# A change to a kernel

A Trainium2 kernel in Tile for eight cores. Each change is traced through the code before it is run; then its result is given, and at the end why.

## The inputs

From the reference program:

~~~python
kernel_name = 'mk_recurrent_d1_jaxref_r8_79795c'
~~~

The reference program's inputs, by name, type and shape, before any split over the cores:

~~~text
L0_attn_X: bfloat16 [8, 512, 128]
L0_attn_W_KQV: bfloat16 [384, 128]
L0_attn_W_O: bfloat16 [128, 128]
L0_ffn_norm_scale: bfloat16 [128]
L0_ffn_gate_w: bfloat16 [128, 8]
L0_ffn_gate_b: bfloat16 [8]
L0_ffn_mlp1_w: bfloat16 [8, 128, 512]
L0_ffn_mlp1_b: bfloat16 [8, 512]
L0_ffn_mlp2_w: bfloat16 [8, 256, 128]
L0_ffn_mlp2_b: bfloat16 [8, 128]
~~~

## The kernel

This version passes the check below.

~~~python
from contextlib import ExitStack
import numpy as np
import ml_dtypes
import concourse.bass as bass
from concourse import libnrt, mybir
BF = mybir.dt.bfloat16
F32 = mybir.dt.float32
ACT = mybir.ActivationFunctionType
ALU = mybir.AluOpType
ENG = mybir.EngineType
NH, DH, S, D, E = 16, 8, 512, 128, 8
ALPHA, LIMIT = 1.702, 7.0
SILU_CAP = ALPHA * LIMIT / (1.0 + float(np.exp(-ALPHA * LIMIT)))
def input_shard_spec():
    return {"L0_attn_X": (("core_a", "core_b", "hbm"), None, None)}
def _tables():
    bf = ml_dtypes.bfloat16
    p = np.arange(128)
    inv = 1.0 / 10000.0 ** (2.0 * ((p % DH) // 2) / DH)
    ang = inv[:, None] * np.arange(S)[None, :]
    sgn = np.where(p % 2 == 0, -1.0, 1.0)[:, None]
    rot = np.concatenate([np.cos(ang), sgn * np.sin(ang)], axis=1).astype(bf)
    qpos = (2 * np.arange(64)[None, :] + np.arange(2)[:, None]).reshape(1, 128)
    causal = np.where(qpos < p[:, None], -1e30, 0.0)
    idm = np.concatenate([np.eye(128), causal], axis=1).astype(bf)
    iota = np.tile(np.arange(8, dtype=np.float32), (128, 1))
    hm = ((p[:, None] // DH) % 4 == np.arange(4)[None, :]).astype(np.float32)
    return rot, idm, np.concatenate([iota, hm], axis=1).astype(np.float32)
def bview(t, offset, dims):
    a = t[:] if not isinstance(t, bass.AP) else t
    return bass.AP(a.tensor, a.offset + offset, [list(a.ap[0])] + [list(d) for d in dims])
def kernel(tc, ins, outs):
    nc = tc.nc
    X = ins["L0_attn_X"]
    out = outs[0]
    rot_np, idm_np, io_np = _tables()
    rot_d = nc.inline_tensor(rot_np, name="tab_rot")
    idm_d = nc.inline_tensor(idm_np, name="tab_idm")
    io_d = nc.inline_tensor(io_np, name="tab_io")
    wt_d = nc.dram_tensor("wt_scratch", [8, S], BF)
    with (
        tc.sbuf_pool(name="sb", bufs=1) as sb,
        tc.sbuf_pool(name="wk", bufs=3) as wk,
        tc.psum_pool(name="ps", bufs=2) as ps,
        ExitStack() as late,
        tc.manual_schedule(engines={ENG.PE, ENG.Activation, ENG.DVE, ENG.Pool}),
    ):
        x = sb.tile([128, 4, D], BF, name="x")
        nc.sync.dma_start(out=x[:].rearrange("p (h j) d -> p h (j d)", h=2),
                          in_=X[0].rearrange("(h p j) d -> p h (j d)", h=2, j=2))
        idt = sb.tile([128, 256], BF, name="idt")
        nc.scalar.dma_start(out=idt[:], in_=idm_d[:, :])
        ident = idt[:, 0:128]
        nsc = sb.tile([128, 1], BF, name="nsc")
        nc.gpsimd.dma_start(out=nsc[:], in_=ins["L0_ffn_norm_scale"][:].unsqueeze(1))
        gw = sb.tile([128, E], BF, name="gw")
        nc.gpsimd.dma_start(out=gw[:], in_=ins["L0_ffn_gate_w"][:, :])
        b1 = sb.tile([128, E, 4], BF, name="b1")
        nc.gpsimd.dma_start(out=b1[:], in_=ins["L0_ffn_mlp1_b"][:, :].rearrange("e (p k) -> p e k", k=4))
        gb = sb.tile([128, E], BF, name="gb")
        nc.gpsimd.dma_start(out=gb[:], in_=ins["L0_ffn_gate_b"][:].partition_broadcast(128))
        io = sb.tile([128, 12], F32, name="io")
        nc.gpsimd.dma_start(out=io[:], in_=io_d[:, :])
        b2r = sb.tile([8, D], BF, name="b2r")
        nc.gpsimd.dma_start(out=b2r[:], in_=ins["L0_ffn_mlp2_b"][:, :])
        w1 = sb.tile([128, E, 512], BF, name="w1")
        def load_w1(e0, e1):
            nc.sync.dma_start(out=w1[:, e0:e1, :], in_=ins["L0_ffn_mlp1_w"][e0:e1].rearrange("e d f -> d e f"))
        wkqv = sb.tile([128, 3, D], BF, name="wkqv")
        nc.sync.dma_start(out=wkqv[:], in_=ins["L0_attn_W_KQV"][:, :].rearrange("(c e) d -> e c d", e=128))
        load_w1(0, 2)
        wo = sb.tile([128, D], BF, name="wo")
        nc.sync.dma_start(out=wo[:], in_=ins["L0_attn_W_O"][:, :])
        rot = sb.tile([128, 2 * S], BF, name="rot")
        nc.sync.dma_start(out=rot[:], in_=rot_d[:, :])
        C, Sn = rot[:, 0:S], rot[:, S:2 * S]
        load_w1(2, 5)
        load_w1(5, 8)
        w2 = sb.tile([128, E, 2, D], BF, name="w2")
        nc.sync.dma_start(out=w2[:], in_=ins["L0_ffn_mlp2_w"][:, :, :].rearrange("e (p c) d -> p e c d", c=2))
        warm = sb.tile([128, 1], F32, name="warm")
        nc.vector.memset(warm[:], 1.0)
        nc.scalar.activation(warm[:], warm[:], ACT.Sqrt)
        every = sb.tile([128, 2, 8, 2 * D], BF, name="every")
        nc.vector.memset(every[:], 0.0)
        wpad = sb.tile([128, 4, 128], BF, name="wpad")
        nc.gpsimd.memset(wpad[:], 0.0)
        NPZ = 4
        pzs = []
        for i in range(NPZ):
            pz = sb.tile([128, 4, 256], BF, name=f"pz{i}")
            nc.gpsimd.memset(pz[:, :, 0:64], 0.0)
            pzs.append(pz)
        b2p = sb.tile([128, D], BF, name="b2p")
        nc.gpsimd.memset(b2p[:], 0.0)
        st = sb.tile([128, 4, 6], F32, name="st")
        mv = sb.tile([128, 4, 2], F32, name="mv")
        for t in range(4):
            nc.vector.bn_stats(st[:, t, :], x[:, t, :])
        for t in range(4):
            nc.vector.bn_aggr(mv[:, t, :], st[:, t, :])
        mean, var = mv[:, :, 0], mv[:, :, 1]
        ve = sb.tile([128, 2, 4], F32, name="ve")
        s8 = sb.tile([128, 2, 4], F32, name="s8")
        r8 = sb.tile([128, 2, 4], F32, name="r8")
        r12 = sb.tile([128, 4], F32, name="r12")
        nm1 = sb.tile([128, 4], F32, name="nm1")
        nc.vector.tensor_scalar(ve[:, 0, :], var, 1e-5, None, ALU.add)
        nc.vector.reciprocal(r12[:], ve[:, 0, :])
        nc.vector.tensor_tensor(ve[:, 1, :], var, r12[:], ALU.mult)
        nc.vector.tensor_scalar(ve[:, 1, :], ve[:, 1, :], 1e-5, None, ALU.add)
        nc.scalar.activation(s8[:], ve[:], ACT.Sqrt)
        nc.scalar.activation(warm[:], warm[:], ACT.Silu)
        ns32 = sb.tile([128, 1], F32, name="ns32")
        nc.scalar.copy(ns32[:], nsc[:])
        nc.vector.reciprocal(r8[:], s8[:])
        r1 = r8[:, 0, :]
        nc.vector.tensor_tensor(r12[:], r1, r8[:, 1, :], ALU.mult)
        nc.vector.scalar_tensor_tensor(nm1[:], mean, -1.0, r1, ALU.mult, ALU.mult)
        xn = sb.tile([128, 4, D], BF, name="xn")
        zt = sb.tile([128, 4, D], BF, name="zt")
        for t in range(4):
            nc.vector.tensor_scalar(zt[:, t, :], x[:, t, :], mv[:, t, 0:1], r12[:, t:t + 1], ALU.subtract, ALU.mult)
        for t in range(4):
            nc.scalar.activation(xn[:, t, :], x[:, t, :], ACT.Identity, scale=r1[:, t:t + 1], bias=nm1[:, t:t + 1])
        b1g = sb.tile([128, E, 2], F32, name="b1g")
        b1l = sb.tile([128, E, 2], F32, name="b1l")
        b1v = b1[:].rearrange("p e (c two) -> p e c two", two=2)
        nc.scalar.mul(b1g[:], b1v[:, :, :, 0], ALPHA)
        tT = sb.tile([128, S], BF, name="tT")
        xnT = sb.tile([128, S], BF, name="xnT")
        wT = sb.tile([128, 6, 128], BF, name="wT")
        wTp = sb.tile([128, S], BF, name="wTp")
        wB = sb.tile([128, E, S], BF, name="wB")
        sl = sb.tile([128, E, 2, S], BF, name="sl")
        kr = sb.tile([128, S], BF, name="kr")
        qr = sb.tile([128, S], BF, name="qr")
        vx = sb.tile([128, 4, NH, DH + 1], BF, name="vx")
        qm = sb.tile([128, 4, S], BF, name="qm")
        kmh = sb.tile([128, 4, S], BF, name="kmh")
        def w1s(e, c, lin):
            return bview(w1, e * 512 + 2 * c + lin, [[4, 128]])
        def silu_gate(e):
            g = ps.tile([128, 2, S], F32, tag="s", name="g")
            for c in range(2):
                nc.tensor.matmul(g[:, c, :], lhsT=w1s(e, c, 0), rhs=tT[:], start=True, stop=True)
            for c in range(2):
                nc.scalar.activation(sl[:, e, c, :], g[:, c, :], ACT.Silu, scale=ALPHA, bias=b1g[:, e, c:c + 1])
        with tc.psum_pool(name="pm", bufs=4) as pm:
            def mtile(shape, dt=F32):
                return pm.tile(shape, dt, tag="m", name="m")
            pt = mtile([128, 4, 128], BF)
            for c in range(3):
                nc.tensor.transpose(pt[:, c, :], wkqv[:, c, :], ident)
            nc.tensor.transpose(pt[:, 3, :], wo[:], ident)
            nc.vector.tensor_copy(wT[:, 0:4, :], pt[:])
            for c in range(2):
                sw = wT[:, 4 + c, :].rearrange("p (i two) -> p i two", two=2)
                src = wT[:, c, :].rearrange("p (i two) -> p i two", two=2)
                nc.gpsimd.tensor_copy(sw[:, :, 0], src[:, :, 1])
                nc.gpsimd.tensor_copy(sw[:, :, 1], src[:, :, 0])
            nc.gpsimd.tensor_scalar(b1l[:], b1v[:, :, :, 1], 1.0, None, ALU.add)
            nc.gpsimd.memset(vx[:], 1.0)
            nc.gpsimd.memset(qm[:], 0.0)
            nc.gpsimd.tensor_scalar(b2p[0:8, :], b2r[:], ALPHA, None, ALU.mult)
            pt = mtile([128, S], BF)
            for t in range(4):
                nc.tensor.transpose(pt[:, t * 128:(t + 1) * 128], zt[:, t, :], ident)
            nc.vector.tensor_scalar(tT[:], pt[:], ns32[:], None, ALU.mult)
            lg_p = mtile([128, 4, E])
            for t in range(4):
                nc.tensor.matmul(lg_p[:, t, :], lhsT=tT[:, t * 128:(t + 1) * 128], rhs=gw[:], start=True, stop=True)
            silu_gate(0)
            lg = sb.tile([128, 4, E], F32, name="lg")
            nc.vector.tensor_tensor(lg[:], lg_p[:], gb[:].unsqueeze(1).to_broadcast([128, 4, E]), ALU.add)
            mx = sb.tile([128, 4, 8], F32, name="mx")
            mi = sb.tile([128, 4, 8], mybir.dt.uint32, name="mi")
            mif = sb.tile([128, 4, 8], F32, name="mif")
            for t in range(4):
                nc.vector.max(mx[:, t, :], lg[:, t, :])
            for t in range(4):
                nc.vector.max_index(mi[:, t, :], mx[:, t, :], lg[:, t, :])
            dv = sb.tile([128, 4], F32, name="dv")
            pk = sb.tile([128, 2, 4], F32, name="pk")
            nc.vector.tensor_tensor(dv[:], mx[:, :, 0], mx[:, :, 1], ALU.subtract)
            nc.vector.tensor_copy(mif[:], mi[:])
            th = sb.tile([128, 4], F32, name="th")
            nc.scalar.activation(th[:], dv[:], ACT.Tanh, scale=0.5)
            pt = mtile([128, S])
            for t in range(4):
                nc.tensor.matmul(bview(pt, (t // 2) * 256 + t % 2, [[2, 128]]), lhsT=xn[:, t, :], rhs=ident,
                                 start=True, stop=True, skip_group_check=True)
            nc.vector.tensor_copy(xnT[:], pt[:])
            silu_gate(1)
            iob = io[:, 0:8].unsqueeze(1).to_broadcast([128, 4, 8])
            eqs = [sb.tile([128, 4, 8], F32, name=f"eq{k}") for k in range(2)]
            for k in range(2):
                nc.vector.tensor_tensor(eqs[k][:], iob, mif[:, :, k:k + 1].to_broadcast([128, 4, 8]), ALU.is_equal)
            for k in range(2):
                nc.vector.tensor_scalar(pk[:, k, :], th[:], (0.5 - k) / ALPHA, 0.5 / ALPHA, ALU.mult, ALU.add)
            for k in range(2):
                nc.vector.tensor_tensor(eqs[k][:], eqs[k][:], pk[:, k, :].unsqueeze(2).to_broadcast([128, 4, 8]), ALU.mult)
            nc.vector.tensor_tensor(wpad[:, :, 0:8], eqs[0][:], eqs[1][:], ALU.add)
            def rot_mm(ci):
                p1 = mtile([128, S])
                nc.tensor.matmul(p1[:], lhsT=wT[:, ci, :], rhs=xnT[:], start=True, stop=True)
                p2 = mtile([128, S])
                nc.tensor.matmul(p2[:], lhsT=wT[:, 4 + ci, :], rhs=xnT[:], start=True, stop=True)
                return p1, p2
            def rot_mul(ps12):
                t1 = wk.tile([128, S], BF, name="rp1")
                nc.vector.tensor_tensor(t1[:], ps12[0][:], C, ALU.mult)
                t2 = wk.tile([128, S], BF, name="rp2")
                nc.vector.tensor_tensor(t2[:], ps12[1][:], Sn, ALU.mult)
                return t1, t2
            def kmask(eng, j):
                eng.tensor_scalar(kmh[:, j, :], kr[:], io[:, 8 + j:9 + j], None, ALU.mult)
            kps = rot_mm(0)
            silu_gate(2)
            kt = rot_mul(kps)
            nc.vector.tensor_tensor(kr[:], kt[0][:], kt[1][:], ALU.add)
            pt = mtile([128, S], BF)
            for t in range(4):
                nc.tensor.transpose(pt[:, t * 128:(t + 1) * 128], wpad[:, t, :], ident)
            nc.vector.tensor_copy(wTp[:], pt[:])
            nc.sync.dma_start(out=wt_d[:, :], in_=wTp[0:8, :])
            nc.sync.dma_start(out=wB[:, 0:2, :], in_=wt_d[0:2, :].partition_broadcast(128))
            nc.sync.dma_start(out=wB[:, 2:8, :], in_=wt_d[2:8, :].partition_broadcast(128))
            qps = rot_mm(1)
            pv = mtile([128, 4, D])
            for t in range(4):
                nc.tensor.matmul(pv[:, t, :], lhsT=xnT[:, t * 128:(t + 1) * 128], rhs=wT[:, 2, :], start=True, stop=True)
            silu_gate(3)
            kmask(nc.gpsimd, 2)
            kmask(nc.gpsimd, 3)
            qt = rot_mul(qps)
            nc.vector.tensor_tensor(qr[:], qt[0][:], qt[1][:], ALU.add)
            kmask(nc.vector, 0)
            kmask(nc.vector, 1)
            for g in range(4):
                eng = nc.vector if g < 2 else nc.gpsimd
                eng.tensor_copy(qm[32 * g:32 * g + 32, g, :], qr[32 * g:32 * g + 32, :])
            nc.vector.tensor_copy(vx[:, :, :, 0:DH], pv[:].rearrange("p t (h d) -> p t h d", d=DH))
        pl = late.enter_context(tc.psum_pool(name="pl", bufs=2, reuse_waits="tile"))
        py = late.enter_context(tc.psum_pool(name="py", bufs=1, reuse_waits="tile"))
        y_p = py.tile([128, 4, D], F32, tag="y", name="y_p")
        mine = sb.tile([128, 4, D], BF, name="mine")
        att = sb.tile([128, 4, D], BF, name="att")
        gate = sb.tile([128, 4, D], F32, name="gate")
        z = sb.tile([128, 4, D], F32, name="z")
        tz = sb.tile([128, 4, D], F32, name="tz")
        rsc = float(DH) ** -0.5
        lcs, scs, acts, pbs, sps, ops = {}, {}, {}, {}, {}, {}
        def ltile(shape, dt=F32):
            return pl.tile(shape, dt, tag="l", name="l")
        def lin(e):
            lc = wk.tile([128, 2, S], BF, name="lc")
            for c in range(2):
                l = ltile([128, S])
                nc.tensor.matmul(l[:], lhsT=w1s(e, c, 1), rhs=tT[:], start=True, stop=True)
                nc.vector.tensor_tensor(lc[:, c, :], l[:], b1l[:, e, c:c + 1].to_broadcast([128, S]), ALU.add)
            nc.vector.tensor_scalar(lc[:], lc[:], LIMIT + 1.0, 1.0 - LIMIT, ALU.min, ALU.max)
            lcs[e] = lc
        def glu(e):
            sc = wk.tile([128, 2, S], BF, name="sc")
            nc.vector.tensor_scalar(sc[:], sl[:, e], SILU_CAP, None, ALU.min)
            nc.vector.tensor_tensor(sc[:], sc[:], wB[:, e, :].unsqueeze(1).to_broadcast([128, 2, S]), ALU.mult)
            scs[e] = sc
        def product(e, eng):
            act = wk.tile([128, 2, S], BF, name="act")
            eng.tensor_tensor(act[:], lcs[e][:], scs[e][:], ALU.mult)
            acts[e] = act
        def second(e):
            act = acts[e]
            for t in (2, 3, 0, 1):
                for c in range(2):
                    nc.tensor.matmul(y_p[:, t, :], lhsT=act[:, c, t * 128:(t + 1) * 128], rhs=w2[:, e, c, :],
                                     start=(e == 0 and t == 2 and c == 0), stop=(e == E - 1 and c == 1),
                                     skip_group_check=True)
        def second_bias():
            for t in range(4):
                nc.tensor.matmul(y_p[:, t, :], lhsT=wTp[:, t * 128:(t + 1) * 128], rhs=b2p[:], start=False, stop=False,
                                 skip_group_check=True)
        def ffn_gate(half):
            r = slice(2 * half, 2 * half + 2)
            nc.vector.tensor_tensor(z[:, r, :], y_p[:, r, :], xn[:, r, :], ALU.add)
            nc.scalar.activation(tz[:, r, :], z[:, r, :], ACT.Tanh, scale=0.5)
        def ffn_gate2(half):
            r = slice(2 * half, 2 * half + 2)
            nc.vector.scalar_tensor_tensor(gate[:, r, :], tz[:, r, :], 1.0, z[:, r, :], ALU.add, ALU.mult)
        def heads(u):
            j, g = u // 2, 2 * (u % 2)
            return (4 * g + j, 4 * g + 4 + j)
        def scores(u, half, diag, mask_on_pe):
            sp = ps.tile([128, 2, S], F32, tag="s", name="sp")
            def mm(hh, h, kb, p0, n, off, jst, start):
                nc.tensor.matmul(bview(sp, hh * S + off, [[jst, 2], [1, n]]),
                                 lhsT=kmh[:, h % 4, kb * 128:(kb + 1) * 128],
                                 rhs=bview(qm, (h // 4) * S + 256 * half + 2 * p0, [[1, 2], [2, n]]),
                                 start=start, stop=True, skip_group_check=True)
            for hh, h in enumerate(heads(u)):
                if diag:
                    mm(hh, h, 2 * half, 0, 128, 128, 256, True)
                    mm(hh, h, 2 * half + 1, 64, 64, 64, 256, False)
                    if mask_on_pe:
                        nc.tensor.matmul(bview(sp, hh * S + 64, [[64, 2], [256, 2], [1, 64]]), lhsT=ident,
                                         rhs=bview(idt, 128, [[0, 2], [64, 2], [1, 64]]),
                                         start=False, stop=True, skip_group_check=True)
                else:
                    mm(hh, h, 0, 0, 128, 0, 128, True)
                    mm(hh, h, 1, 0, 128, 256, 128, False)
            if diag:
                pb = pzs[npz[0] % NPZ]
                npz[0] += 1
                nc.scalar.activation(pb[:, :, 64:256], bview(sp, 64, [[256, 4], [1, 192]]), ACT.Exp, scale=rsc)
            else:
                pb = wk.tile([128, 2, S], BF, name="pb", bufs=4)
                nc.scalar.activation(pb[:], sp[:], ACT.Exp, scale=rsc)
            pbs[u, half, diag] = pb
        npz = [0]
        def pool_mask(u, half):
            v = bview(pbs[u, half, True], 64, [[512, 2], [256, 2], [64, 2], [1, 64]])
            nc.gpsimd.affine_select(out=v, in_=v, pattern=[[0, 2], [1, 2], [0, 2], [2, 64]], base=0,
                                    channel_multiplier=-1, compare_op=ALU.is_ge, fill=0.0)
        def values(u, half, diag, first, last):
            if first:
                ops[half] = py.tile([128, 2, NH, DH + 1], F32, tag="o", name="o_p")
            o_p, pb = ops[half], pbs[u, half, diag]
            for hh, h in enumerate(heads(u)):
                st = first and hh == 0
                for j in range(2):
                    if diag:
                        blocks = [(2 * half, 256 * j + 128), (2 * half + 1, 256 * j)]
                    else:
                        blocks = [(0, 128 * j), (1, 256 + 128 * j)]
                    for i, (kb, off) in enumerate(blocks):
                        nc.tensor.matmul(o_p[:, j, h, :], lhsT=bview(pb, hh * S + off, [[1, 128]]),
                                         rhs=vx[:, kb, h, :], start=st, stop=last and i == 1,
                                         skip_group_check=True)
                        st = False
        sums = {}
        def out_norm(half):
            o_p = ops[half]
            rc = wk.tile([128, 2, NH], F32, name="rc")
            nc.vector.reciprocal(rc[:], o_p[:, :, :, DH])
            a = att[:, 2 * half:2 * half + 2, :].rearrange("p t (h d) -> p t h d", d=DH)
            for t in range(2):
                nc.vector.tensor_tensor(a[:, t], o_p[:, t, :, 0:DH],
                                        rc[:, t, :].unsqueeze(2).to_broadcast([128, NH, DH]), ALU.mult)
        def out_proj(half):
            at_p = ltile([128, 2, 128], BF)
            for t in range(2):
                nc.tensor.transpose(at_p[:, t, :], att[:, 2 * half + t, :], ident)
            aT = wk.tile([128, 2, 128], BF, name="aT")
            nc.vector.tensor_copy(aT[:], at_p[:])
            s_p = ltile([128, 2, D])
            for t in range(2):
                nc.tensor.matmul(s_p[:, t, :], lhsT=aT[:, t, :], rhs=wT[:, 3, :], start=True, stop=True)
            sums[half] = s_p
        def out_gate(half):
            r = slice(2 * half, 2 * half + 2)
            sg = wk.tile([128, 2, D], F32, name="sg")
            nc.vector.tensor_tensor(sg[:], sums[half][:], gate[:, r, :], ALU.mult)
            nc.vector.scalar_tensor_tensor(mine[:, r, :], sg[:], 0.5, x[:, r, :], ALU.mult, ALU.add)
        ev = []
        def at(t, fn, *a):
            ev.append((t, len(ev), fn, a))
        T0 = 13.0
        for e in range(4, E):
            at(9.6 + 1.15 * (e - 3), silu_gate, e)
        for e in range(E):
            d = T0 + 0.4 + 2.5 * e
            at(d, lin, e)
            at(d + 1.5, glu, e)
            on_dve = e in (0, 7)
            at(d + 2.45, product, e, nc.vector if on_dve else nc.gpsimd)
            at(d + (3.4 if on_dve else 5.4), second, e)
        at(20, second_bias)
        units = []
        for u in range(8):
            units += [(u, 1, True, 0.70), (u, 1, False, 0.905)]
        units += [(u, 0, True, 0.70) for u in range(8)]
        t = 17.6
        for i, (u, half, diag, dur) in enumerate(units):
            at(t - 0.9, scores, u, half, diag, half == 0)
            if half == 1 and diag:
                at(t + dur, pool_mask, u, half)
            first = (half == 1 and i == 0) or (half == 0 and u == 0)
            last = half == 0 or not diag
            at(t + dur + (0.9 if half == 1 and diag else 0.3), values, u, half, diag, first, last)
            t += dur
            if i == 15:
                at(t + 0.5, out_norm, 1)
                at(t + 2.5, out_proj, 1)
        t_att = t + 0.6
        t_moe = T0 + 0.4 + 2.5 * 7 + 3.4 + 0.4
        at(t_moe, ffn_gate, 1)
        at(t_moe + 0.01, ffn_gate, 0)
        at(t_moe + 0.9, ffn_gate2, 1)
        at(t_moe + 1.0, out_gate, 1)
        at(t_moe + 1.5, ffn_gate2, 0)
        at(t_att, out_norm, 0)
        at(t_att + 0.01, out_proj, 0)
        at(t_att + 1.2, out_gate, 0)
        for _, _, fn, a in sorted(ev, key=lambda r: r[:2]):
            fn(*a)
        outv = out[:, :, :].rearrange("b (h p j) d -> p h b (j d)", h=2, j=2)
        with tc.collective(replica_groups=[list(range(8))], shared_outs=[every[:]], sems=2) as cc:
            for half in (1, 0):
                sem = cc.sems[half]
                part = mine[:, 2 * half:2 * half + 2, :].rearrange("p j d -> p (j d)")
                for arm in tc.SwitchCoreId([ENG.Pool], n=128):
                    rank = arm.logical % 8
                    phys = [libnrt.logical_to_physical_core_id(arm.logical - rank + r, 0) for r in range(8)]
                    masks = [libnrt.get_dma_mask_from_physical(p, phys[0]) for p in phys]
                    if rank:
                        cc.remote_dma(every[:, half, rank, :], part, remote_sem=sem,
                                      pid=phys[0] % 8, routing_id=arm.pa.rid, dma_engine_mask=masks[rank])
                    else:
                        cc.wait_entry_barrier(synchronizes=[])
                        cc.wait_inc(sem, sum(bin(m).count("1") for m in masks[1:]), acquire=[every[:, half, 1:8, :]])
                nc.sync.dma_start(out=outv[:, half, 0, :], in_=part)
                nc.sync.dma_start(out=outv[:, half, 1:8, :], in_=every[:, half, 1:8, :])
~~~

## The check

Each version is built for the chip and then run in the instruction-level simulator with its race detector on. The run must end, and the outputs must be finite and agree with the reference within bounds. A version can fail by a data race, a semaphore race, a deadlock, NaN or inf, wrong values, a read of memory that it has not written, or a refusal by the build. The simulator fills memory that was never written with NaN and refuses most reads of bytes that still belong to an earlier tile. Tile gives a tile its slot at its first write; tiles of one tag take their slots in the order in which the code first writes them, while other ready work may be reordered; a deadlock over slots is found when the kernel is built. The race detector takes semaphore waits and drains, with what follows from them, as order. Queue order serves between TensorE's matmuls and transposes, except in the row-tile case below; on another engine it does not order a compute instruction's write after an earlier compute instruction's read, whatever the distance. It also counts as data races, when nothing orders them, two engines on one PSUM bank and 32-partition quadrant, reads included; two matmuls from different row tiles of one tiling mode into one bank and quadrant; and two Pool instructions in which different Q7 cores both read or both write the same 16 partitions, the cores being counted from each operand's start partition. A wait on an engine's compute instruction covers its earlier compute instructions. Most reads of SBUF or PSUM bytes last written under another tensor's name are refused, padding included.

## Change 1, to the kernel above

~~~diff
--- before.py
+++ after.py
@@ -81,11 +81,13 @@
         warm = sb.tile([128, 1], F32, name="warm")
         nc.vector.memset(warm[:], 1.0)
         nc.scalar.activation(warm[:], warm[:], ACT.Sqrt)
+        dummy = sb.tile([128, S], BF, name="dummy")
+        nc.vector.memset(dummy[:], 0.0)
         every = sb.tile([128, 2, 8, 2 * D], BF, name="every")
         nc.vector.memset(every[:], 0.0)
         wpad = sb.tile([128, 4, 128], BF, name="wpad")
         nc.gpsimd.memset(wpad[:], 0.0)
-        NPZ = 4
+        NPZ = 6
         pzs = []
         for i in range(NPZ):
             pz = sb.tile([128, 4, 256], BF, name=f"pz{i}")
@@ -149,6 +151,9 @@
         with tc.psum_pool(name="pm", bufs=4) as pm:
             def mtile(shape, dt=F32):
                 return pm.tile(shape, dt, tag="m", name="m")
+            pt = mtile([128, S])
+            for _ in range(10):
+                nc.tensor.matmul(pt[:], lhsT=dummy[:, 0:128], rhs=dummy[:], start=True, stop=True)
             pt = mtile([128, 4, 128], BF)
             for c in range(3):
                 nc.tensor.transpose(pt[:, c, :], wkqv[:, c, :], ident)
@@ -171,6 +176,7 @@
             for t in range(4):
                 nc.tensor.matmul(lg_p[:, t, :], lhsT=tT[:, t * 128:(t + 1) * 128], rhs=gw[:], start=True, stop=True)
             silu_gate(0)
+            silu_gate(1)
             lg = sb.tile([128, 4, E], F32, name="lg")
             nc.vector.tensor_tensor(lg[:], lg_p[:], gb[:].unsqueeze(1).to_broadcast([128, 4, E]), ALU.add)
             mx = sb.tile([128, 4, 8], F32, name="mx")
@@ -191,7 +197,6 @@
                 nc.tensor.matmul(bview(pt, (t // 2) * 256 + t % 2, [[2, 128]]), lhsT=xn[:, t, :], rhs=ident,
                                  start=True, stop=True, skip_group_check=True)
             nc.vector.tensor_copy(xnT[:], pt[:])
-            silu_gate(1)
             iob = io[:, 0:8].unsqueeze(1).to_broadcast([128, 4, 8])
             eqs = [sb.tile([128, 4, 8], F32, name=f"eq{k}") for k in range(2)]
             for k in range(2):
@@ -259,11 +264,12 @@
                 l = ltile([128, S])
                 nc.tensor.matmul(l[:], lhsT=w1s(e, c, 1), rhs=tT[:], start=True, stop=True)
                 nc.vector.tensor_tensor(lc[:, c, :], l[:], b1l[:, e, c:c + 1].to_broadcast([128, S]), ALU.add)
-            nc.vector.tensor_scalar(lc[:], lc[:], LIMIT + 1.0, 1.0 - LIMIT, ALU.min, ALU.max)
             lcs[e] = lc
         def glu(e):
+            lc = lcs[e]
             sc = wk.tile([128, 2, S], BF, name="sc")
             nc.vector.tensor_scalar(sc[:], sl[:, e], SILU_CAP, None, ALU.min)
+            nc.vector.tensor_scalar(lc[:], lc[:], LIMIT + 1.0, 1.0 - LIMIT, ALU.min, ALU.max)
             nc.vector.tensor_tensor(sc[:], sc[:], wB[:, e, :].unsqueeze(1).to_broadcast([128, 2, S]), ALU.mult)
             scs[e] = sc
         def product(e, eng):
@@ -365,35 +371,35 @@
         ev = []
         def at(t, fn, *a):
             ev.append((t, len(ev), fn, a))
-        T0 = 13.0
+        T0 = 14.6
         for e in range(4, E):
-            at(9.6 + 1.15 * (e - 3), silu_gate, e)
+            at(11.0 + 1.15 * (e - 3), silu_gate, e)
         for e in range(E):
-            d = T0 + 0.4 + 2.5 * e
+            d = T0 + 2.5 * e
             at(d, lin, e)
-            at(d + 1.5, glu, e)
+            at(d + 1.2, glu, e)
             on_dve = e in (0, 7)
             at(d + 2.45, product, e, nc.vector if on_dve else nc.gpsimd)
-            at(d + (3.4 if on_dve else 5.4), second, e)
+            at(d + (3.4 if on_dve else 5.8), second, e)
         at(20, second_bias)
         units = []
         for u in range(8):
             units += [(u, 1, True, 0.70), (u, 1, False, 0.905)]
         units += [(u, 0, True, 0.70) for u in range(8)]
-        t = 17.6
+        t = 18.2
         for i, (u, half, diag, dur) in enumerate(units):
             at(t - 0.9, scores, u, half, diag, half == 0)
             if half == 1 and diag:
                 at(t + dur, pool_mask, u, half)
-            first = (half == 1 and i == 0) or (half == 0 and u == 0)
-            last = half == 0 or not diag
-            at(t + dur + (0.9 if half == 1 and diag else 0.3), values, u, half, diag, first, last)
+            first = (half == 1 and i == 1) or (half == 0 and u == 0)
+            last = half == 0 or (half == 1 and diag)
+            at(t + dur + (3.2 if half == 1 and diag else 0.3), values, u, half, diag, first, last)
             t += dur
             if i == 15:
-                at(t + 0.5, out_norm, 1)
-                at(t + 2.5, out_proj, 1)
+                at(t + 1.7, out_norm, 1)
+                at(t + 3.5, out_proj, 1)
         t_att = t + 0.6
-        t_moe = T0 + 0.4 + 2.5 * 7 + 3.4 + 0.4
+        t_moe = T0 + 2.5 * 7 + 3.4 + 0.4
         at(t_moe, ffn_gate, 1)
         at(t_moe + 0.01, ffn_gate, 0)
         at(t_moe + 0.9, ffn_gate2, 1)
~~~

### Trace

1. The hunks, in diff order.
   - Hunk 1: a new SBUF tile `dummy` [128, 512] BF with a DVE memset, and `NPZ` goes from 4 to 6, so there are two more `pz` tiles.
   - Hunk 2: ten warm-up matmuls into a new tile of tag "m".
   - Hunks 3 and 4: `silu_gate(1)` moves up beside `silu_gate(0)`, on tag "s".
   - Hunk 5: the clamp of `lc` moves from `lin` to `glu`.
   - Hunk 6: event times change (`T0`, silu, glu, second, the unit start, values, out_norm, out_proj), as do the `first` and `last` rules for the PSUM tile of tag "o".

2. Are the warm-up operands written, and do they fit? `nc.vector.memset(dummy[:], 0.0)` writes all 512 columns before the matmuls read `dummy[:, 0:128]` and `dummy[:]`. The output is 512 fp32, which is 2 KiB and exactly one bank. `pm` has 4 one-bank slots and `ps` has 2 slots of 2 banks, so 8 banks in all. Nothing reads the result, and each matmul has `start=True`. SBUF grows by 1 KiB for `dummy` and 2 × 2 KiB for the pz tiles. `nc.gpsimd.memset(pz[:, :, 0:64], 0.0)` sits inside the `NPZ` loop, so it zeroes the new pz tiles too.

3. Does `silu_gate(1)` lack an operand at its new place? It reads `w1s(1, c, 0)`, which `load_w1(0, 2)` loaded, along with `tT` and `b1g`, both already written. Tag "s" has two slots: gates 0 and 1 take one each, and each slot is released by ScalarE reads that depend only on those matmuls. This is harmless.

4. Does the moved clamp still precede its reader? For expert e, `lin` is at d, `glu` at d+1.2 and `product` at d+2.45. `glu` takes `lc = lcs[e]` and clamps it before `product` reads it. `lc` has 3 slots: `lin(e+3)` comes at d+7.5, after `product(e)`. `act` also has 3 slots: `product(e+3)` at d+9.95 follows `second(e)` at d+5.8 at the latest. The order holds.

5. Order on `y_p`: `second(0)` is at 14.6+3.4 = 18.0 and issues the only start, so `second_bias` at 20 follows it. `second(1)` is at 17.1+5.8 = 22.9, `second(6)` at 29.6+5.8 = 35.4, and `second(7)` at 32.1+3.4 = 35.5. `t_moe` is 14.6+17.5+3.8 = 35.9, so `ffn_gate` still comes last. The last silu gate, at 11.0+4.6 = 15.6, precedes the first scores at 17.3.

6. Start flag of the half-1 accumulator. Unit i=0 is (0,1,True), with values at 18.2+0.7+3.2 = 22.1. Unit i=1 is (0,1,False): t = 18.9, values at 18.9+0.905+0.3 = 20.105. Values for (1,1,False) come at 21.71. So the non-diagonal unit 0 really is first, `first` at i==1 matches it, and it allocates `ops[1]` before any use. `st` is true for one matmul only, so one clear of the bank's bits serves the whole tile.

7. Are pz buffers overwritten before their values? A pz is reused after 6 diagonal units. Half-0 u=4 is the 13th diagonal and takes index 0, last used by half-1 u=6. That unit's values are at 18.2+9.63+3.9 = 31.73, and the new scores are at 31.04+2.8−0.9 = 32.94. Half-0 u=5 takes index 1, last used by half-1 u=7, whose values are at 33.335; its scores are at 33.64. Both keep their order, though the second by only 0.3.

8. End of half 1, run by hand. Seven pairs take 7 × 1.605 = 11.235, so (7,1,True) starts at t = 29.435. Its values event is `t + dur + 3.2` = 29.435+0.7+3.2 = 33.335. Unit i=15, (7,1,False), starts at 30.135 and ends at t = 31.04, with its values at 31.34. `at(t + 1.7, out_norm, 1)` gives 32.74. Does `out_norm(1)` precede the last diagonal values? Yes: 32.74 < 33.335. In emitted order `out_norm(1)` reads `o_p` before unit 7's diagonal contribution to heads 11 and 15 is added.

9. When is `ops[0]` made? Half-0 u=0 starts at 31.04 and its values are at 31.04+0.7+0.3 = 32.04, with `first` true. So `py.tile(..., tag="o")` and its first matmul come at 32.04, ahead of `out_norm(1)` at 32.74 and of `values(7,1,True)` at 33.335. Before the change, `out_norm(1)` at t+0.5 preceded this at t+1.0, and the last diagonal values were earlier still.

10. Can `ops[0]` have a slot of its own? `py` is built with `bufs=1`, so tag "o" has one slot. The banks are 4 for `ps`, 2 for `pl`, one for "y" and one for "o": all eight. The first write of `ops[0]` therefore has to wait for the release of `ops[1]`, which depends on every accessor of it, including `values(7,1,True)` on TensorE and `out_norm(1)` on DVE.

11. Can TensorE get past that wait? `tc.manual_schedule(engines={ENG.PE, ...})` lists PE, so its emitted order stands. The matmuls of `values(0,0,True)` sit ahead of those of `values(7,1,True)` in the same queue. The former wait for `ops[1]` to be released; the release needs the latter, which are behind. This is a cycle. The Trainium skill's PSUM page says matmuls start and complete in program order, so the hardware queue offers no way round it. Half-1 u=6's diagonal values, at 31.73, are ahead of the block and play no part.

12. Remaining places: `out_proj(1)` at 34.54 follows `out_norm(1)`. `out_gate(1)` at 36.9 frees its "l" slot before `out_proj(0)` at 37.25. The collective tail is untouched.

13. Ranking. The slot cycle on tag "o" follows from event times alone and holds on every schedule that keeps PE's order; it should be found when the kernel is built. The early `out_norm(1)` of step 8 would give wrong values for heads 11 and 15, but only if the kernel got as far as running. The forecast is a deadlock.

Verdict before the run: it deadlocks (chance of passing: 3 in 100).

### Result

The version deadlocked.

~~~text
concourse.bass_interp.DeadlockException: Deadlock detected!
Tile o_p_763 (needed by I-764, InstMatmult from kernel.py::343) is waiting for a slot of tag 'o' of pool 'py' (bufs=1); all of that tag's slots are held by o_p_445.
If the tiles on a line above must be live at the same time, raise bufs= for their tag or give some of them another tag.
Core 0, ins I-765, InstMatmult from kernel.py::343 deadlocked waiting for instruction I-764, InstMatmult from kernel.py::343 to start in instruction I-765
Core 0, ins I-766, InstMatmult from kernel.py::343 deadlocked waiting for instruction I-765, InstMatmult from kernel.py::343 to start in instruction I-766
Core 0, ins I-770, InstMatmult from kernel.py::343 deadlocked waiting for instruction I-765, InstMatmult from kernels/tile_own_7
~~~

## Trying a fix

Steps 9 to 11 found this cycle: likely o_p_763 is `ops[0]`, first written by I-764, and o_p_445 is `ops[1]`, holding the only slot of tag 'o' (bufs=1). I-765 and I-766 queue behind; the last message line is cut. Step 8's early `out_norm(1)` needs moving too.

~~~diff
--- before.py
+++ after.py
@@ -387,5 +387,5 @@
             units += [(u, 1, True, 0.70), (u, 1, False, 0.905)]
         units += [(u, 0, True, 0.70) for u in range(8)]
-        t = 18.2
+        t, t_o = 18.2, 0.0
         for i, (u, half, diag, dur) in enumerate(units):
             at(t - 0.9, scores, u, half, diag, half == 0)
@@ -394,8 +394,9 @@
             first = (half == 1 and i == 1) or (half == 0 and u == 0)
             last = half == 0 or (half == 1 and diag)
-            at(t + dur + (3.2 if half == 1 and diag else 0.3), values, u, half, diag, first, last)
+            at(max(t + dur + (3.2 if half == 1 and diag else 0.3), t_o), values, u, half, diag, first, last)
             t += dur
             if i == 15:
-                at(t + 1.7, out_norm, 1)
+                t_o = t + 2.5
+                at(t + 2.4, out_norm, 1)
                 at(t + 3.5, out_proj, 1)
         t_att = t + 0.6
~~~

The last half-1 values stay at 33.335, `out_norm(1)` moves to 33.44 and half-0 values start no earlier than 33.54, so `ops[1]` is complete, read and releasable first. Units 0 to 2 of half 0 tie and keep insertion order; unit 7 stays at 36.94, before 37.24. Reused pz tiles hold: scores at 34.34 and 35.04 follow values at 33.54. `out_proj(1)` stays at 34.54. No memory is added. A race hidden by the deadlock remains the risk. Chance of passing: 88 in 100.

The patched version passed the check.

The pass confirms that the patched order builds and gives right values in the simulator; the patched version was not run on a chip. It tests the floor on the half-0 values and the later `out_norm(1)` together, so neither is proven alone. The patch cures the slot cycle for the check and keeps the change's 3.2 delay. In event times, the half-0 values of units 0 to 2 move 1.5, 0.8 and 0.1 later, and `out_norm(1)` moves 0.7 later. The printed code shows no other place to mend.

## Why change 1 failed

The deciding rule is Tile's: a tag with one slot passes it on only when every accessor of the old tile is done, and the listed engines keep the emitted order. Before the change the accessors of `ops[1]` came first: with `t = 17.6`, values of (7,1,True) at 30.435, `out_norm(1)` at 30.94, and the first write of `ops[0]` at 31.44.

The trace left out a second route to the same block. `lin(7)` at 32.1 has its matmuls behind the blocked one at 32.04, and `out_norm(1)` at 32.74 sits on DVE behind the add that reads them. Earlier diagonal values alone would not have opened it. The patched version closes both routes, since `values(7,1,True)` at 33.335, `lin(7)` and `out_norm(1)` at 33.44 now precede 33.54.

On a chip. The build stops while the instructions are being ordered, so no program exists and nothing reaches a chip.

The trace in hindsight. Steps 8 to 11 decided it and hold. The second fault it named, `out_norm(1)` before unit 7's diagonal values, was not run alone; the patched version lacks it, with 33.335 before 33.44. The build stop left steps 2 to 7 and 12 unsettled for the failing version; the patched version's pass supports the lines it shares with it, but does not test each alone.

To carry over. When event times change under a manual schedule, list the accessors of each tile whose slot is reused and the first write of the tile that takes the slot. Check that no such accessor, and nothing it waits for directly or through the kept order of an engine, is queued behind that write on an engine that keeps its emitted order.
